# A change to a kernel

A Trainium2 kernel in raw Bass. Each change is traced through the code before it is run; then its result is given, and at the end why.

## The inputs

The reference program's inputs, by name, type and shape:

~~~text
x: float32 [8, 64, 512]
ctx_1024: float32 [8, 1601, 512]
L0_xattn_Wq: float32 [512, 512]
L0_xattn_bq: float32 [512]
L0_xattn_Wk: float32 [512, 512]
L0_xattn_bk: float32 [512]
L0_xattn_Wv: float32 [512, 512]
L0_xattn_bv: float32 [512]
L0_attn_Wq: float32 [512, 512]
L0_attn_Wk: float32 [512, 512]
L0_attn_Wv: float32 [512, 512]
L0_attn_gq: float32 [32]
L0_attn_gk: float32 [32]
L0_attn_Wo: float32 [512, 512]
L0_attn_bo: float32 [512]
L0_attn_ln_w: float32 [512]
L0_attn_ln_b: float32 [512]
L0_ffn_gate_w: float32 [8, 512]
L0_ffn_w_gate: float32 [8, 256, 512]
L0_ffn_w_up: float32 [8, 256, 512]
L0_ffn_w_down: float32 [8, 512, 256]
~~~

## The kernel

This version passes the check below. Parts that the changes do not touch are left out, as marked.

~~~python
from contextlib import ExitStack
import concourse.bass as bass
from concourse import mybir
B, S, D = 8, 64, 512
KEYS = 1601
P = 128
DC = D // P
PAIRS = B // 2
FULL = KEYS // P
TAIL = KEYS - FULL * P
KT = FULL + 1
GT = 2
GROUPS = -(-KT // GT)
CHUNKS = [(0, 4), (4, 8), (8, FULL), (FULL, KT)]
NCH = len(CHUNKS)
HEADS, HD = 16, 32
HPC = P // HD
THRESH, SHARP = 0.29514, 15.0
EPS = 1e-5
NORM_EPS = 1e-12
E, I = 8, 256
IC = I // P
SLOTS = P
EROWS = 512
MAXR = -(-EROWS // SLOTS)
OWN = 2
NVEC = 4
ROWV = 2 * D + 2 * HD
STEPS = ("sum", "on", "y", "norm", "a2", "v", "q", "graw", "k", "kT", "turn", "align0", "align1", "gT", "col", "o", "hnorm", "h", "route", "rank")
BY_SCORES = {0: ("sum",), 1: ("on",), 2: ("y",), 3: ("norm",), 4: ("a2",), 5: ("v",), 6: ("q", "graw", "k"), 7: ("kT",), 8: ("turn",),
             10: ("align0", "align1"), 12: ("gT",), 13: ("col",)}
BY_MAX = ("o",)
BY_SUMS = {1: ("hnorm", "h"), 2: ("route",), 3: ("rank",)}
LAST_SCORES = {0: ("sum",), 1: ("on",), 2: ("y",), 3: ("norm",), 5: ("a2",), 6: ("v",), 8: ("q", "graw")}
LAST_MAX = ("k",)
LAST_SUMS = {0: ("kT",), 2: ("turn",)}
_B, _L = PAIRS - 2, PAIRS - 1
ENDING = ((_L, "sum"), (_B, "align0"), (_B, "align1"), (_L, "on"), (_B, "gT"), (_B, "col"), (_L, "y"), (_L, "norm"), (_B, "o"),
# ... lines 39 to 41 left out
MAX_AT = {5: 0, 9: 1, 13: 2}
MOVES = KT + NCH // 2
AFTER = dict(zip(STEPS, STEPS[1:] + ("end",)))
LINKS = {"sum": 1, "y": 2, "q": 1, "k": 1, "o": 2, "route": 5, "rank": 2}
LINK_AT = {}
ATT_LINKS = 0
# ... lines 48 to 50 left out
LINK_AT["end"] = ATT_LINKS
SOFT_LINKS = NCH + 2
COUNT_LINKS = 3
ROUND_LINKS = 3 + E
def program(nc, A):
    f32, f16, i32 = mybir.dt.float32, mybir.dt.float16, mybir.dt.int32
    ALU, ACT, AX = mybir.AluOpType, mybir.ActivationFunctionType, mybir.AxisListType
    scale = float(D) ** -0.5
    ctx = ExitStack()
    with ctx:
        def sb(name, shape, dt=f32):
            return ctx.enter_context(nc.sbuf_tensor(name + "_sb", shape, dt))
        def sem(name):
            return ctx.enter_context(nc.semaphore(name))
        CTX = sb("CTX", [P, 2 * KT * D])
        ctxb = CTX[:, :].rearrange("p (k t d) -> p k t d", k=2, t=KT)
        CT = sb("CT", [P, 2 * 2 * DC * GT * P])
        ctxT = CT[:, :].rearrange("p (a k c n) -> p a k c n", a=2, k=2, c=DC)
        iotaS = CT[:, 0:E * SLOTS]
        PR = sb("PR", [P, KEYS + KT * P])
        prow = PR[:, 0:KEYS]
        probs = PR[:, KEYS:KEYS + KT * P].rearrange("p (t q) -> p t q", t=KT)
        pick = PR[:, 0:PAIRS * E * SLOTS // 2].bitcast(f16).rearrange("p (a n) -> p a n", a=PAIRS)
        QK = sb("QK", [P, DC * B * S])
        qk = QK[:, :].rearrange("p (c n) -> p c n", c=DC)
# ... lines 76 to 78 left out
        WV = sb("WV", [P, DC * D])
        wv = WV[:, :].rearrange("p (c n) -> p c n", c=DC)
        AW = sb("AW", [P, 3 * DC * D])
        awq, awk, awv = (AW[:, i * DC * D:(i + 1) * DC * D].rearrange("p (c n) -> p c n", c=DC) for i in range(3))
        AO = sb("AO", [P, DC * D])
        awo = AO[:, :].rearrange("p (c n) -> p c n", c=DC)
        WQK = sb("WQK", [P, 2 * DC * D])
        wq = WQK[:, 0:DC * D].rearrange("p (c n) -> p c n", c=DC)
# ... lines 87 to 89 left out
        XW = DC * 2 * I + IC * D
        FF = sb("FF", [P, OWN * XW])
        xall = AW[:, 0:PAIRS * D].rearrange("p (a d) -> p a d", a=PAIRS)
        xn = AW[:, PAIRS * D:2 * PAIRS * D].rearrange("p (a d) -> p a d", a=PAIRS)
        xnT = AW[:, 2 * PAIRS * D:3 * PAIRS * D].rearrange("p (c n) -> p c n", c=DC)
        qpT = AO[:, :].rearrange("p (c n) -> p c n", c=DC)
# ... lines 96 to 102 left out
        def tile(name):
            return sb(name, [P, D])
        qcur = sb("qcur", [P, DC, P])
# ... lines 106 to 117 left out
        vec = sb("vec", [P, NVEC, DC])
# ... lines 119 to 121 left out
        before = sb("before", [P, P], f16)
        ones16 = sb("ones16", [P, P], f16)
        token = sb("token", [P, PAIRS], f16)
# ... lines 125 to 130 left out
        call = sb("call", [P, PAIRS])
        ccur = sb("ccur", [P, 1])
# ... lines 133 to 142 left out
        onehot = sb("onehot", [P, E], f16)
        onesum = sb("onesum", [P, E], f16)
        slot = sb("slot", [P, PAIRS])
        cnt = sb("cnt", [P, 16])
# ... lines 147 to 149 left out
        tok = sb("tok", [SLOTS, 3, E])
        idxg = sb("idxg", [SLOTS, E], i32)
        idxs = sb("idxs", [SLOTS, E], i32)
        def bank(name, n=1):
            return ctx.enter_context(nc.psum_tensor(name, [P, n * 512], f32))
        TR = [bank("TR0"), bank("TR1")]
        SC = bank("SC", 3)
        ST = bank("ST")
        AB = [bank("A0"), bank("A1")]
        def is_last(p):
            return isinstance(p, int) and p == PAIRS - 1
        def places_of(p):
            if is_last(p):
                return x1_l, vs_l, rawT_l, normT_l, XR_l, TR[0], TR[1]
            return x1_own, vs_own, rawT_own, normT_own, XR_own, AB[0], AB[1]
        def gate_up(e):
            return AB[e % 2][:, 0:2 * IC * SLOTS].rearrange("p (m n) -> p m n", m=2 * IC)
        chunk_scores = [SC[:, lo * P:hi * P] for lo, hi in CHUNKS[:-1]] + [ST[:, 0:TAIL]]
        down_bank = [SC[:, 0:D], SC[:, D:2 * D]]
        scratch = nc.dram_tensor("rows", (B * S, 2 * D), f32, kind="Internal").ap()
        names = """passed x_in0 x_in1 wq_in wkT_in vec_in rowv_in wv_in aq_in ak_in av_in awo_in gwT_in
            half_made part_made const_made bias_made ln0_eps ln0_pow xn_made xnT_turned xnT_act xnT_dve
            qp_made qp_moved qk_made qk_moved c_made c_moved gmul gred masks_zeroed
            qcur_made turned0 turned1 moved0 moved1 scored shift_made exp_made pv_chunk rsum_made on_made on_turned pvt_made
            x_loaded xbv_made y_made x1_made x1b_made var1 pow1
            a2_made ratio_made a2_turned rawT_made normT_made v_made v_moved q_made q_sq ssq powq qh_made
            k_made k_sq ssk powk k_moved graw_made graw_moved gates_made vp_made q_turned qmask_act qmask_dve
            k_turned kT_made al_made scaled_made res_made resbd_made col_made gq_made gq_turned gqT_made cgT_made
            o_made x2_made var3 pow3 h_made h_turned hT_made lg_made top_made en_made hot_made
            xr_made xr_free rank_made sum_hot slot_made iota_made count_made rounds_made
            pick_made tok_made idx_made x_turned xT_moved gu_made gate_made act_made y2_made yout_made
            pro_chain soft_chain att_chain round_chain""".split()
        s = {n: sem(n) for n in names}
        s_ctx = [[sem(f"ctx_in{k}{c}") for c in range(NCH)] for k in range(2)]
# ... lines 184 to 187 left out
        def earlier(eng, name, n):
            if not isinstance(n, int) or n > 0:
                eng.wait_ge(s[name], n)
        def earlier_last(eng, name, n):
            if isinstance(n, int) and n > 0:
                eng.wait_ge(s[name], n)
        def settle(eng):
            eng.sem_inc(s["passed"], 1)
        def turned_bank(bank):
            return bank[:, :].rearrange("p (c n) -> p c n", c=DC)
        def move_keys(eng, copy, p, k, t):
            if t >= KT:
                return
            grp, w = t // GT, P if t < FULL else TAIL
            eng.wait_ge(s[f"turned{k}"], MOVES * p + t + 1)
            earlier(eng, "scored", GROUPS * p + (grp - 1 if grp else 0))
            copy(ctxT[:, grp % 2, k, :, (t % GT) * P:(t % GT) * P + w], turned_bank(TR[k])[:, :, 0:w]).then_inc(s[f"moved{k}"], 1)
        def move_numerators(eng, copy, p, c):
            lo, hi = CHUNKS[c]
            w = P if c < NCH - 1 else TAIL
            eng.wait_ge(s[f"turned{c % 2}"], MOVES * p + KT + c // 2 + 1)
            copy(probs[0:w, lo:hi, :], TR[c % 2][0:w, 0:(hi - lo) * P].rearrange("p (t q) -> p t q", q=P)).then_inc(s[f"moved{c % 2}"], 1)
        @block.sync
        def _(sp):
            def load_ctx(b, k, c):
                lo, hi = CHUNKS[c]
                if c < NCH - 1:
                    src = A["ctx"][bass.ds(b, 1), 0:FULL * P, :].rearrange("a (p t) d -> p (a t) d", t=FULL)[:, lo:hi, :]
                    sp.dma_start(ctxb[:, k, lo:hi, :], src).then_inc(s_ctx[k][c], 16)
                else:
                    src = A["ctx"][bass.ds(b, 1), FULL * P:KEYS, :].rearrange("a p d -> p (a d)")
                    sp.dma_start(ctxb[0:TAIL, k, FULL, :], src).then_inc(s_ctx[k][c], 16)
            def load_pair(p):
                for c in range(NCH):
                    earlier(sp, "pv_chunk", NCH * (p - 1) + c + 1)
                    for k in range(2):
                        load_ctx(2 * p + k, k, c)
            def load_weight(dst, name, signal):
                sp.dma_start(dst, A[name].rearrange("(c p) n -> p c n", p=P)).then_inc(s[signal], 16)
            def load_expert(e):
                sp.dma_start(wgu[e], A["wgu"][e]).then_inc(s_w[e], 16)
                sp.dma_start(wdn[e], A["wdn"][e]).then_inc(s_w[e], 16)
            def load_x(p):
                earlier(sp, "x1_made", p)
                sp.dma_start(xrow[:, :], A["x"][bass.ds(p * P, P), :]).then_inc(s["x_loaded"], 16)
            def store_rows(p):
                sp.wait_ge(s["xr_made"], p + 1)
                sp.dma_start(scratch[bass.ds(p * P, P), :], places_of(p)[4][:, :]).then_inc(s["xr_free"], 16)
            sp.sem_inc(s["xr_free"], 16)
            for i in range(2):
                sp.dma_start(xall[:, 2 * i:2 * i + 2, :], A["x"][2 * i * P:(2 * i + 2) * P, :].rearrange("(a p) d -> p a d", p=P)).then_inc(s[f"x_in{i}"], 16)
            load_weight(wq, "wq", "wq_in")
            load_weight(wkT, "wkT", "wkT_in")
            load_x(0)
            load_pair(0)
            load_weight(wv, "wv", "wv_in")
            sp.wait_ge(s["qk_made"], DC)
            sp.wait_ge(s["c_made"], 1)
            load_weight(awq, "awq", "aq_in")
            load_weight(awk, "awk", "ak_in")
            load_weight(awv, "awv", "av_in")
            load_weight(awo, "awo", "awo_in")
            load_pair(1)
            for e in range(OWN):
                load_expert(e)
            with sp.Fori(1, PAIRS - 1) as p:
                load_x(p)
                load_pair(p + 1)
                store_rows(p - 1)
            load_x(PAIRS - 1)
            sp.wait_ge(s["pv_chunk"], NCH * PAIRS)
            for e in range(OWN, OWN + 4):
                load_expert(e)
            sp.wait_ge(s["y_made"], PAIRS)
            load_expert(OWN + 4)
            sp.wait_ge(s["col_made"], PAIRS)
            load_expert(E - 1)
            store_rows(PAIRS - 2)
            store_rows(PAIRS - 1)
            sp.wait_ge(s["xr_free"], 16 * PAIRS + 16)
        @block.gpsimd
        def _(pool):
# ... lines 270 to 286 left out
            g.iota(token[:], pattern=[[P, PAIRS]], base=1, channel_multiplier=1,
                   allow_small_or_imprecise_dtypes=True).then_inc(s["const_made"], 1)
            pool.dma_start(vec[:], A["vec"]).then_inc(s["vec_in"], 16)
            pool.dma_start(rowv[:], A["rowv"].partition_broadcast(P)).then_inc(s["rowv_in"], 16)
            pool.dma_start(gwT[:], A["gwT"]).then_inc(s["gwT_in"], 16)
            for i in range(2):
                pool.wait_ge(s["ln0_eps"], i + 1)
                g.tensor_tensor(rstd[:, 2 * i:2 * i + 2], rstd[:, 2 * i:2 * i + 2], nhalf[:, 0:2], ALU.pow).then_inc(s["ln0_pow"], 1)
            def pair_inputs(p):
                pool.wait_ge(s["qk_moved"], DC)
                pool.wait_ge(s["c_moved"], 1)
                earlier(pool, "scored", GROUPS * p)
                earlier(pool, "shift_made", p)
                g.tensor_copy(qcur[:], qk[:, :, bass.ds(p * P, P)]).then_inc(s["qcur_made"], 1)
                g.tensor_copy(ccur[:], call[:, bass.ds(p, 1)]).then_inc(s["qcur_made"], 1)
            def add_bv(p):
                pool.wait_ge(s["x_loaded"], 16 * p + 16)
                g.tensor_tensor(xrow[:], xrow[:], bv, ALU.add).then_inc(s["xbv_made"], 1)
            def attention(p, step):
                x1, vs, rawT, normT, XR, A0, A1 = places_of(p)
                if step == "norm":
                    pool.wait_ge(s["half_made"], 3)
                    pool.wait_ge(s["var1"], 3 * p + 3)
                    g.tensor_tensor(rstd[:, 0:3], rstd[:, 0:3], halves[:], ALU.pow).then_inc(s["pow1"], 1)
                elif step == "a2":
                    pool.wait_ge(s["a2_made"], p + 1)
                    g.tensor_tensor(x1[:, :], x1[:, :], bo, ALU.add).then_inc(s["x1b_made"], 1)
                elif step == "q":
                    pool.wait_ge(s["ssq"], p + 1)
                    g.tensor_tensor(rn[:, 0:HEADS], ss[:, 0:HEADS], nhalf[:, 0:HEADS], ALU.pow).then_inc(s["powq"], 1)
                elif step == "k":
                    pool.wait_ge(s["ssk"], p + 1)
                    g.tensor_tensor(rn[:, HEADS:], ss[:, HEADS:], nhalf[:, HEADS:], ALU.pow).then_inc(s["powk"], 1)
                elif step == "turn":
                    pool.wait_ge(s["gates_made"], p + 1)
                    pool.wait_ge(s["v_moved"], p + 1)
                    v3 = vs[:, :].rearrange("p (h d) -> p h d", h=HEADS)
                    g.tensor_tensor(v3, v3, gates[:, HEADS:].unsqueeze(2).to_broadcast([P, HEADS, HD]), ALU.mult).then_inc(s["vp_made"], 1)
                elif step == "hnorm":
                    pool.wait_ge(s["var3"], p + 1)
                    g.tensor_tensor(rstd[:, 3:4], rstd[:, 3:4], nhalf[:, 0:1], ALU.pow).then_inc(s["pow3"], 1)
                elif step == "rank":
                    pool.wait_ge(s["rank_made"], p + 1)
                    g.tensor_tensor(onesum[:], onesum[:], onehot[:], ALU.add).then_inc(s["sum_hot"], 1)
            pair_inputs(0)
            pool.wait_ge(s["rowv_in"], 16)
            pool.wait_ge(s["aq_in"], 16)
            pool.wait_ge(s["ak_in"], 16)
            for n in range(2 * DC):
# ... lines 336 to 338 left out
                if n >= 2:
                    pool.wait_ge(s["gred"], n - 1)
                g.tensor_tensor((sq, kh)[n % 2][:, :].rearrange("p (h d) -> p h d", h=HEADS), w, gv, ALU.mult).then_inc(s["gmul"], 1)
            pool.wait_ge(s["qk_made"], DC)
            g.memset(WQK[:], 0.0).then_inc(s["masks_zeroed"], 1)
            with pool.Fori(1, PAIRS - 1) as p:
                pair_inputs(p)
                add_bv(p - 1)
                for step in STEPS:
                    attention(p - 1, step)
            pair_inputs(PAIRS - 1)
            add_bv(PAIRS - 2)
            for step in STEPS[:STEPS.index("turn") + 1]:
                attention(PAIRS - 2, step)
            add_bv(PAIRS - 1)
            pool.wait_ge(s["scored"], GROUPS * PAIRS)
            g.iota(iotaS.rearrange("p (e i) -> p e i", e=E), pattern=[[EROWS, E], [1, SLOTS]], base=0, **loose).then_inc(s["iota_made"], 1)
            for p, step in ENDING:
                attention(p, step)
            pool.wait_ge(s["rounds_made"], 1)
            nr = pool.value_load(rounds[0:1, 0:1], min_val=1, max_val=MAXR)
            pool.wait_ge(s["xr_free"], 16 * PAIRS + 16)
            with pool.Fori(0, nr) as r:
                pool.wait_ge(s["idx_made"], 2 * r + 2)
                settle(pool)
                for e in range(E):
                    g.indirect_dma_start(out=got[e], out_offset=None, in_=scratch[:, :],
                                         in_offset=bass.IndirectOffsetOnAxis(ap=idxg[:, e:e + 1], axis=0)).then_inc(s_got[e], 16)
                for e in range(E):
                    pool.wait_ge(s["yout_made"], E * r + e + 1)
                    settle(pool)
                    g.indirect_dma_start(out=A["out"][:, :], out_offset=bass.IndirectOffsetOnAxis(ap=idxs[:, e:e + 1], axis=0),
                                         in_=yout[e % 2][0:SLOTS, :], in_offset=None,
                                         bounds_check=B * S - 1, oob_is_err=False).then_inc(s_stored[e % 2], 16)
                for i in range(2):
                    pool.wait_ge(s_stored[i], 16 * (E // 2) * (r + 1))
                settle(pool)
        @block.scalar
        def _(act):
            a = nc.scalar
            for t in range(0, PAIRS, 2):
                act.wait_ge(s["xnT_turned"], t + 1)
                a.copy(xnT[:, :, t * P:(t + 1) * P], turned_bank(TR[0])).then_inc(s["xnT_act"], 1)
            act.wait_ge(s["vec_in"], 16)
            for m in range(DC):
                act.wait_ge(s["qp_made"], m + 1)
                a.activation(qpT[:, m, :], AB[m % 2][:, :], ACT.Identity, bias=vec[:, 0, m:m + 1]).then_inc(s["qp_moved"], 1)
            for m in range(DC):
                act.wait_ge(s["qk_made"], m + 1)
                a.copy(qk[:, m, :], AB[m % 2][:, :]).then_inc(s["qk_moved"], 1)
            act.wait_ge(s["c_made"], 1)
            a.copy(call[:], ST[:, 0:PAIRS]).then_inc(s["c_moved"], 1)
            def exponentials(p):
                act.wait_ge(s["shift_made"], p + 1)
                earlier(act, "pv_chunk", NCH * p)
                for c, (lo, hi) in enumerate(CHUNKS):
                    keys = slice(lo * P, min(hi * P, KEYS))
                    a.activation(prow[:, keys], chunk_scores[c], ACT.Exp, bias=mx[:, NCH + 2:NCH + 3], scale=scale,
                                 accum_out=esum[:, c:c + 1]).then_inc(s["exp_made"], 1)
            def attention(p, step):
                x1, vs, rawT, normT, XR, A0, A1 = places_of(p)
                if step == "sum":
                    act.wait_ge(s["rsum_made"], p + 1)
                    act.wait_ge(s["pv_chunk"], NCH * (p + 1))
                    a.activation(on[:], ST[:, :], ACT.Identity, scale=esum[:, NCH + 1:NCH + 2]).then_inc(s["on_made"], 1)
                elif step == "on":
                    act.wait_ge(s["on_turned"], p + 1)
                    a.copy(rawT[:, :, :], turned_bank(A1)).then_inc(s["pvt_made"], 1)
                elif step == "a2":
                    act.wait_ge(s["a2_turned"], p + 1)
                    a.copy(rawT[:, :, :], turned_bank(A1)).then_inc(s["rawT_made"], 1)
                elif step == "v":
                    act.wait_ge(s["v_made"], p + 1)
                    act.wait_ge(s["ratio_made"], p + 1)
                    a.activation(vs[:, :], A0[:, :], ACT.Identity, scale=ratio[:, 0:1]).then_inc(s["v_moved"], 1)
                elif step == "q":
                    act.wait_ge(s["q_made"], p + 1)
                    a.activation(sq[:], A1[:, :], ACT.Square).then_inc(s["q_sq"], 1)
                elif step == "k":
                    act.wait_ge(s["k_made"], p + 1)
                    a.copy(kh[:], A0[:, :]).then_inc(s["k_moved"], 1)
                    act.wait_ge(s["ssq"], p + 1)
                    a.activation(sq[:], A0[:, :], ACT.Square).then_inc(s["k_sq"], 1)
                elif step == "graw":
                    act.wait_ge(s["graw_made"], p + 1)
                    a.copy(graw[:], ST[:, 0:2 * HEADS]).then_inc(s["graw_moved"], 1)
                elif step == "kT":
                    act.wait_ge(s["k_turned"], p + 1)
                    a.copy(rawT[:, :, :], turned_bank(A0)).then_inc(s["kT_made"], 1)
                elif step == "turn":
                    act.wait_ge(s["q_turned"], p + 1)
                    for j in range(2):
                        q = slice(HD * j, HD * (j + 1))
                        a.copy(qmask[q, :, j, :], turned_bank(A1)[q, :, :]).then_inc(s["qmask_act"], 1)
                    act.wait_ge(s["gates_made"], p + 1)
                    a.copy(gq[:, :].rearrange("p (h d) -> p h d", h=HEADS),
                           gates[:, 0:HEADS].unsqueeze(2).to_broadcast([P, HEADS, HD])).then_inc(s["gq_made"], 1)
                elif step in ("align0", "align1"):
                    half = int(step[-1])
                    act.wait_ge(s["scaled_made"], 2 * p + half + 1)
                    a.activation(res[:, 2 * half:2 * half + 2, :], res[:, 2 * half:2 * half + 2, :], ACT.Tanh,
                                 scale=SHARP / 2, bias=tbias[:, 0:1]).then_inc(s["res_made"], 1)
                elif step == "gT":
                    act.wait_ge(s["gq_turned"], p + 1)
                    a.copy(gqT, turned_bank(A1)).then_inc(s["gqT_made"], 1)
                elif step == "h":
                    act.wait_ge(s["h_turned"], p + 1)
                    a.copy(normT[:, :, :], turned_bank(A1)).then_inc(s["hT_made"], 1)
                elif step == "route":
                    act.wait_ge(s["top_made"], p + 1)
                    a.activation(sm[:, 2:3], sm[:, 0:1], ACT.Exp, scale=-1.0).then_inc(s["en_made"], 1)
            act.wait_ge(s["bias_made"], 1)
            for t in range(KT):
                move_keys(act, a.copy, 0, 0, t)
            exponentials(0)
            for c in range(0, NCH, 2):
                move_numerators(act, a.copy, 0, c)
            def pair(p, by_scores, by_max, by_sums):
# ... lines 457 to 485 left out
        def _(dve):
            v = nc.vector
            def linker(name, base):
                n = [0]
                def step(ins, settled=False):
                    n[0] += 1
                    ins.then_inc(s[name], 1)
                    dve.wait_ge(s[name], base + n[0])
                    if settled:
                        settle(dve)
                return step, n
# ... lines 497 to 510 left out
                v.tensor_copy(xnT[:, :, t * P:(t + 1) * P], turned_bank(TR[1])).then_inc(s["xnT_dve"], 1)
            def maximum(p, c):
                link, _ = linker("soft_chain", SOFT_LINKS * p + c)
                dve.wait_ge(s["scored"], GROUPS * p + min(CHUNKS[c][1] // GT, GROUPS - 1) + (c == NCH - 1))
                link(v.tensor_reduce(mx[:, c:c + 1], chunk_scores[c], AX.X, ALU.max))
            def shift(p):
                maximum(p, NCH - 1)
                link, n = linker("soft_chain", SOFT_LINKS * p + NCH)
                link(v.tensor_reduce(mx[:, NCH:NCH + 1], mx[:, 0:NCH], AX.X, ALU.max))
                dve.wait_ge(s["qcur_made"], 2 * p + 2)
                link(v.tensor_tensor(mx[:, NCH + 1:NCH + 2], mx[:, NCH:NCH + 1], ccur[:], ALU.add))
                v.tensor_scalar(mx[:, NCH + 2:NCH + 3], mx[:, NCH + 1:NCH + 2], ccur[:, 0:1], -scale, ALU.subtract, ALU.mult).then_inc(s["shift_made"], 1)
                assert n[0] + NCH == SOFT_LINKS
            def heads(x):
                return x[:, :].rearrange("p (h d) -> p h d", h=HEADS)
            links_made = [ATT_LINKS * (PAIRS - 2)]
            def attention(p, step):
                x1, vs, rawT, normT, XR, A0, A1 = places_of(p)
                def start(k):
                    return linker("att_chain", links_made[0] if isinstance(p, int) else ATT_LINKS * p + LINK_AT[k])
                def statistics(link, x, i):
                    link(v.bn_stats(st[:, i, :], x), settled=True)
                    link(v.bn_aggr(mv[:, i, :], st[:, i, :]))
# ... lines 534 to 620 left out
                elif step == "rank":
                    dve.wait_ge(s["rank_made"], p + 1)
                    link(v.tensor_tensor(rt[:, 1, :], A1[:, 0:E], ebase[:], ALU.add))
                    link(v.tensor_tensor(rt[:, 1, :], rt[:, 1, :], onehot[:], ALU.mult))
                    v.tensor_reduce(slot[:, bass.ds(p, 1)], rt[:, 1, :], AX.X, ALU.add).then_inc(s["slot_made"], 1)
                    dve.wait_ge(s["sum_hot"], p + 1)
                assert LINK_AT[step] + n[0] == LINK_AT[AFTER[step]]
                if isinstance(p, int):
                    links_made[0] += n[0]
            def choose(i):
                v.tensor_scalar(pick[:, i, :], iotaS, slot[:, i:i + 1], None, ALU.is_equal).then_inc(s["pick_made"], 1)
            dve.wait_ge(s["const_made"], 8)
            dve.wait_ge(s["vec_in"], 16)
# ... lines 634 to 668 left out
            for p, step in ENDING:
# ... lines 670 to 676 left out
                elif (p, step) == (PAIRS - 1, "hnorm"):
                    dve.wait_ge(s["slot_made"], PAIRS - 1)
                    choose(PAIRS - 2)
            dve.wait_ge(s["slot_made"], PAIRS)
            choose(PAIRS - 1)
            link, n = linker("round_chain", 0)
            dve.wait_ge(s["count_made"], 1)
            link(v.tensor_reduce(cnt[:, 0:1], AB[0][:, 0:E], AX.X, ALU.max))
            link(v.tensor_scalar(cnt[:, 2:2 + MAXR - 1], limits[:], cnt[:, 0:1], None, ALU.is_lt))
            link(v.tensor_reduce(cnt[:, 1:2], cnt[:, 2:2 + MAXR - 1], AX.X, ALU.add))
            v.tensor_scalar(rounds[0:1, 0:1], cnt[0:1, 1:2], 1.0, None, ALU.add).then_inc(s["rounds_made"], 1)
            assert n[0] == COUNT_LINKS
            dve.wait_ge(s["rounds_made"], 1)
            nr = dve.value_load(rounds[0:1, 0:1], min_val=1, max_val=MAXR)
            with dve.Fori(0, nr) as r:
                link, n = linker("round_chain", COUNT_LINKS + ROUND_LINKS * r)
                dve.wait_ge(s["tok_made"], r + 1)
                link(v.tensor_scalar(tok[:, 0, :], ST[0:SLOTS, 0:E], 0.0, 2.0 * B * S, ALU.is_equal, ALU.mult))
                v.tensor_scalar(idxg[:], ST[0:SLOTS, 0:E], -1.0, 0.0, ALU.add, ALU.max).then_inc(s["idx_made"], 1)
                link(v.tensor_scalar(tok[:, 1, :], ST[0:SLOTS, 0:E], -1.0, None, ALU.add))
                v.tensor_tensor(idxs[:], tok[:, 0, :], tok[:, 1, :], ALU.add).then_inc(s["idx_made"], 1)
                dve.wait_ge(s["pick_made"], PAIRS * r + PAIRS)
                link(v.tensor_scalar(slot[:], slot[:], float(-SLOTS), None, ALU.add))
                def move_x(e):
                    dve.wait_ge(s["x_turned"], E * r + e + 1)
                    if e >= 2:
                        dve.wait_ge(s["gu_made"], E * r + e - 1)
                    v.tensor_copy(xsT[:, e % 2, :, :], TR[e % 2][:, 0:DC * SLOTS].rearrange("p (c n) -> p c n", c=DC)).then_inc(s["xT_moved"], 1)
                def finish(e):
                    dve.wait_ge(s["y2_made"], E * r + e + 1)
                    if e >= 2:
                        dve.wait_ge(s_stored[e % 2], 16 * ((E // 2) * r + e // 2))
                    v.tensor_tensor(yout[e % 2][0:SLOTS, :], down_bank[e % 2][0:SLOTS, :], got[e][:, D:], ALU.add).then_inc(s["yout_made"], 1)
# ... lines 710 to 726 left out
        def _(pe):
            t_ = nc.tensor
            pe.wait_ge(s["const_made"], 8)
            def turn_rows(bank, rows, n, w=P):
                for c in range(DC):
                    last = t_.transpose(bank[:, c * w:c * w + n], rows[:, c * P:(c + 1) * P], ident[0:n, 0:n])
                return last
            def project(bank, left, right):
                for c in range(DC):
                    last = t_.matmul(bank[:, :], left[:, c, :], right[:, c, :], start=(c == 0), stop=(c == DC - 1))
                return last
            for t in range(PAIRS):
                pe.wait_ge(s["xn_made"], t + 1)
                earlier(pe, ("xnT_act", "xnT_dve")[t % 2], t // 2)
                turn_rows(TR[t % 2], xn[:, t, :], P).then_inc(s["xnT_turned"], 1)
            pe.wait_ge(s["wq_in"], 16)
            pe.wait_ge(s["xnT_act"], PAIRS // 2)
            pe.wait_ge(s["xnT_dve"], PAIRS // 2)
            for m in range(DC):
                earlier(pe, "qp_moved", m - 1)
                for c in range(DC):
                    last = t_.matmul(AB[m % 2][:, :], wq[:, c, m * P:(m + 1) * P], xnT[:, c, :], start=(c == 0), stop=(c == DC - 1))
                last.then_inc(s["qp_made"], 1)
            pe.wait_ge(s["wkT_in"], 16)
            pe.wait_ge(s["qp_moved"], DC)
            for m in range(DC):
                earlier(pe, "qk_moved", m - 1)
                for c in range(DC):
                    last = t_.matmul(AB[m % 2][:, :], wkT[:, c, m * P:(m + 1) * P], qpT[:, c, :], start=(c == 0), stop=(c == DC - 1))
                last.then_inc(s["qk_made"], 1)
            pe.wait_ge(s["vec_in"], 16)
            for p in range(PAIRS):
                for c in range(DC):
                    last = t_.matmul(ST[:, p:p + 1], qpT[:, c, p * P:(p + 1) * P], vec[:, 1, c:c + 1], start=(c == 0), stop=(c == DC - 1))
            last.then_inc(s["c_made"], 1)
            def turn_keys(p, t):
                if t >= KT:
                    return
                w = P if t < FULL else TAIL
                for k in range(2):
                    for c, (lo, _) in enumerate(CHUNKS):
                        if t == lo:
                            pe.wait_ge(s_ctx[k][c], 16 * p + 16)
                    earlier(pe, f"moved{k}", MOVES * p + t)
                    turn_rows(TR[k], ctxb[0:w, k, t, :], w, P).then_inc(s[f"turned{k}"], 1)
            def score(p, grp, half):
                lo, n = grp * GT, GT * P if grp < GROUPS - 1 else TAIL
                if half == 0:
                    for k in range(2):
                        pe.wait_ge(s[f"moved{k}"], MOVES * p + min(lo + GT, KT))
                    if grp == 0:
                        pe.wait_ge(s["qcur_made"], 2 * p + 2)
                        earlier(pe, "exp_made", NCH * p)
                    if grp == GROUPS - 1:
                        earlier(pe, "graw_moved", p)
                        if isinstance(p, int) and p == 0:
                            pe.wait_ge(s["c_moved"], 1)
                out = SC[:, lo * P:lo * P + n] if grp < GROUPS - 1 else ST[:, 0:n]
                for c in range(2 * half, 2 * half + 2):
                    for k in range(2):
# ... lines 787 to 790 left out
            def turn_numerators(p, c):
                lo, hi = CHUNKS[c]
                pe.wait_ge(s["exp_made"], NCH * p + c + 1)
                pe.wait_ge(s[f"moved{c % 2}"], MOVES * p + KT + c // 2)
                for t in range(lo, hi):
                    w = P if t < FULL else TAIL
                    last = t_.transpose(TR[c % 2][0:w, (t - lo) * P:(t - lo + 1) * P], prow[:, t * P:t * P + w], ident[:, :])
                last.then_inc(s[f"turned{c % 2}"], 1)
            def weigh(p, c):
                lo, hi = CHUNKS[c]
                pe.wait_ge(s[f"moved{c % 2}"], MOVES * p + KT + c // 2 + 1)
                if c == 0:
                    pe.wait_ge(s["exp_made"], NCH * (p + 1))
                for t in range(lo, hi):
                    w = P if t < FULL else TAIL
                    for k in range(2):
                        q = slice(k * S, (k + 1) * S)
                        last = t_.matmul(ST[q, :], probs[0:w, t, q], ctxb[0:w, k, t, :], start=(t == 0), stop=(t == KT - 1))
                last.then_inc(s["pv_chunk"], 1)
            def attention(p, step):
# ... lines 811 to 880 left out
                elif step == "rank":
                    pe.wait_ge(s["hot_made"], p + 1)
                    earlier_last(pe, "sum_hot", p)
                    t_.matmul(A1[:, 0:E], before[:], onehot[:], start=True, stop=False)
                    t_.matmul(A1[:, 0:E], ones16[:], onesum[:], start=False, stop=True).then_inc(s["rank_made"], 1)
            def scores(p, by_scores):
                turn_keys(p, 0)
                turn_keys(p, 1)
                for u in range(2 * GROUPS):
                    for step in by_scores.get(u, ()):
                        attention(p - 1, step)
                    turn_keys(p, GT + u)
                    score(p, u // 2, u % 2)
            def sums(p, by_max, by_sums):
                for step in by_max:
                    attention(p - 1, step)
                turn_numerators(p, 0)
                for c in range(NCH):
                    if c + 1 < NCH:
                        turn_numerators(p, c + 1)
                    for step in by_sums.get(c, ()):
                        attention(p - 1, step)
                    weigh(p, c)
            scores(0, {})
            sums(0, (), {})
            with pe.Fori(1, PAIRS - 1) as p:
                scores(p, BY_SCORES)
                sums(p, BY_MAX, BY_SUMS)
            scores(PAIRS - 1, LAST_SCORES)
            sums(PAIRS - 1, LAST_MAX, LAST_SUMS)
            for p, step in ENDING:
                attention(p, step)
            pe.wait_ge(s["sum_hot"], PAIRS)
            pe.wait_ge(s["slot_made"], PAIRS)
            t_.matmul(AB[0][:, 0:E], ones16[:], onesum[:], start=True, stop=True).then_inc(s["count_made"], 1)
            pe.wait_ge(s["rounds_made"], 1)
            nr = pe.value_load(rounds[0:1, 0:1], min_val=1, max_val=MAXR)
            with pe.Fori(0, nr) as r:
                pe.wait_ge(s["pick_made"], PAIRS * r + PAIRS)
                for e in range(E):
                    for i in range(PAIRS):
                        last = t_.matmul(ST[0:SLOTS, e:e + 1], pick[:, i, e * SLOTS:(e + 1) * SLOTS], token[:, i:i + 1],
                                         start=(i == 0), stop=(i == PAIRS - 1))
                last.then_inc(s["tok_made"], 1)
                def turn_x(e):
                    pe.wait_ge(s_got[e], 16 * r + 16)
                    if e >= 2:
                        pe.wait_ge(s["xT_moved"], E * r + e - 1)
                    turn_rows(TR[e % 2], got[e], SLOTS, SLOTS).then_inc(s["x_turned"], 1)
                def down(e):
                    pe.wait_ge(s["act_made"], E * r + e + 1)
                    if e >= 2:
                        pe.wait_ge(s["yout_made"], E * r + e - 1)
                    for c in range(IC):
                        last = t_.matmul(down_bank[e % 2][0:SLOTS, :], hact[:, e % 2, c, :], wdn[e][:, c, :],
                                         start=(c == 0), stop=(c == IC - 1))
                    last.then_inc(s["y2_made"], 1)
                turn_x(0)
                for e in range(E):
                    if e + 1 < E:
                        turn_x(e + 1)
                    pe.wait_ge(s_w[e], 32)
                    pe.wait_ge(s["xT_moved"], E * r + e + 1)
                    if e >= 2:
                        pe.wait_ge(s["act_made"], E * r + e - 1)
                    for m in range(2 * IC):
                        for c in range(DC):
# ... lines 948 to 953 left out
def kernel(**inputs):
# ... lines 955 to 958 left out
    def column(v):
        return v.reshape(DC, P).T
# ... lines 961 to 975 left out
    A = {k: nc.dram_tensor(k, v.shape, mybir.dt.from_np(v.dtype), kind="ExternalInput").ap() for k, v in arrays.items()}
    A["out"] = nc.dram_tensor("out", (B * S, D), mybir.dt.float32, kind="ExternalOutput").ap()
# ... lines 978 to 981 left out
~~~

## The check

Each version is built for the chip and then run in the instruction-level simulator with its race detector on. The run must end, and the outputs must be finite and agree with the reference within bounds. A version can fail by a data race, a semaphore race, a deadlock, NaN or inf, wrong values, a read of memory that it has not written, or a refusal by the build. The simulator fills memory that was never written with NaN and refuses most reads of bytes that still belong to an earlier tile.

## Change 1, to the kernel above

~~~diff
--- before.py
+++ after.py
@@ -51,7 +51,7 @@
 LINK_AT["end"] = ATT_LINKS
 SOFT_LINKS = NCH + 2
 COUNT_LINKS = 3
-ROUND_LINKS = 3 + E
+ROUND_LINKS = 4 + E
 def program(nc, A):
     f32, f16, i32 = mybir.dt.float32, mybir.dt.float16, mybir.dt.int32
     ALU, ACT, AX = mybir.AluOpType, mybir.ActivationFunctionType, mybir.AxisListType
@@ -170,14 +170,14 @@
         names = """passed x_in0 x_in1 wq_in wkT_in vec_in rowv_in wv_in aq_in ak_in av_in awo_in gwT_in
             half_made part_made const_made bias_made ln0_eps ln0_pow xn_made xnT_turned xnT_act xnT_dve
             qp_made qp_moved qk_made qk_moved c_made c_moved gmul gred masks_zeroed
-            qcur_made turned0 turned1 moved0 moved1 scored shift_made exp_made pv_chunk rsum_made on_made on_turned pvt_made
+            qcur_made ccur_made turned0 turned1 moved0 moved1 scored shift_made exp_made pv_chunk rsum_made on_made on_turned pvt_made
             x_loaded xbv_made y_made x1_made x1b_made var1 pow1
             a2_made ratio_made a2_turned rawT_made normT_made v_made v_moved q_made q_sq ssq powq qh_made
             k_made k_sq ssk powk k_moved graw_made graw_moved gates_made vp_made q_turned qmask_act qmask_dve
             k_turned kT_made al_made scaled_made res_made resbd_made col_made gq_made gq_turned gqT_made cgT_made
             o_made x2_made var3 pow3 h_made h_turned hT_made lg_made top_made en_made hot_made
             xr_made xr_free rank_made sum_hot slot_made iota_made count_made rounds_made
-            pick_made tok_made idx_made x_turned xT_moved gu_made gate_made act_made y2_made yout_made
+            pick_made tok_made idxg_made idxs_made x_turned xT_moved gu_made gate_made act_made y2_made yout_made
             pro_chain soft_chain att_chain round_chain""".split()
         s = {n: sem(n) for n in names}
         s_ctx = [[sem(f"ctx_in{k}{c}") for c in range(NCH)] for k in range(2)]
@@ -241,11 +241,12 @@
             load_x(0)
             load_pair(0)
             load_weight(wv, "wv", "wv_in")
-            sp.wait_ge(s["qk_made"], DC)
-            sp.wait_ge(s["c_made"], 1)
+            sp.wait_ge(s["qp_made"], 2 * DC)
             load_weight(awq, "awq", "aq_in")
             load_weight(awk, "awk", "ak_in")
             load_weight(awv, "awv", "av_in")
+            sp.wait_ge(s["qk_made"], DC)
+            sp.wait_ge(s["c_made"], 1)
             load_weight(awo, "awo", "awo_in")
             load_pair(1)
             for e in range(OWN):
@@ -292,13 +293,14 @@
             for i in range(2):
                 pool.wait_ge(s["ln0_eps"], i + 1)
                 g.tensor_tensor(rstd[:, 2 * i:2 * i + 2], rstd[:, 2 * i:2 * i + 2], nhalf[:, 0:2], ALU.pow).then_inc(s["ln0_pow"], 1)
-            def pair_inputs(p):
+            def pair_queries(p):
                 pool.wait_ge(s["qk_moved"], DC)
+                earlier(pool, "scored", GROUPS * p)
+                g.tensor_copy(qcur[:], qk[:, :, bass.ds(p * P, P)]).then_inc(s["qcur_made"], 1)
+            def pair_bias(p):
                 pool.wait_ge(s["c_moved"], 1)
-                earlier(pool, "scored", GROUPS * p)
                 earlier(pool, "shift_made", p)
-                g.tensor_copy(qcur[:], qk[:, :, bass.ds(p * P, P)]).then_inc(s["qcur_made"], 1)
-                g.tensor_copy(ccur[:], call[:, bass.ds(p, 1)]).then_inc(s["qcur_made"], 1)
+                g.tensor_copy(ccur[:], call[:, bass.ds(p, 1)]).then_inc(s["ccur_made"], 1)
             def add_bv(p):
                 pool.wait_ge(s["x_loaded"], 16 * p + 16)
                 g.tensor_tensor(xrow[:], xrow[:], bv, ALU.add).then_inc(s["xbv_made"], 1)
@@ -325,10 +327,10 @@
                 elif step == "hnorm":
                     pool.wait_ge(s["var3"], p + 1)
                     g.tensor_tensor(rstd[:, 3:4], rstd[:, 3:4], nhalf[:, 0:1], ALU.pow).then_inc(s["pow3"], 1)
-                elif step == "rank":
+                elif step == "rank" and not is_last(p):
                     pool.wait_ge(s["rank_made"], p + 1)
                     g.tensor_tensor(onesum[:], onesum[:], onehot[:], ALU.add).then_inc(s["sum_hot"], 1)
-            pair_inputs(0)
+            pair_queries(0)
             pool.wait_ge(s["rowv_in"], 16)
             pool.wait_ge(s["aq_in"], 16)
             pool.wait_ge(s["ak_in"], 16)
@@ -341,12 +343,15 @@
                 g.tensor_tensor((sq, kh)[n % 2][:, :].rearrange("p (h d) -> p h d", h=HEADS), w, gv, ALU.mult).then_inc(s["gmul"], 1)
             pool.wait_ge(s["qk_made"], DC)
             g.memset(WQK[:], 0.0).then_inc(s["masks_zeroed"], 1)
+            pair_bias(0)
             with pool.Fori(1, PAIRS - 1) as p:
-                pair_inputs(p)
+                pair_queries(p)
+                pair_bias(p)
                 add_bv(p - 1)
                 for step in STEPS:
                     attention(p - 1, step)
-            pair_inputs(PAIRS - 1)
+            pair_queries(PAIRS - 1)
+            pair_bias(PAIRS - 1)
             add_bv(PAIRS - 2)
             for step in STEPS[:STEPS.index("turn") + 1]:
                 attention(PAIRS - 2, step)
@@ -359,12 +364,14 @@
             nr = pool.value_load(rounds[0:1, 0:1], min_val=1, max_val=MAXR)
             pool.wait_ge(s["xr_free"], 16 * PAIRS + 16)
             with pool.Fori(0, nr) as r:
-                pool.wait_ge(s["idx_made"], 2 * r + 2)
+                pool.wait_ge(s["idxg_made"], r + 1)
                 settle(pool)
                 for e in range(E):
                     g.indirect_dma_start(out=got[e], out_offset=None, in_=scratch[:, :],
                                          in_offset=bass.IndirectOffsetOnAxis(ap=idxg[:, e:e + 1], axis=0)).then_inc(s_got[e], 16)
                 for e in range(E):
+                    if e == 0:
+                        pool.wait_ge(s["idxs_made"], r + 1)
                     pool.wait_ge(s["yout_made"], E * r + e + 1)
                     settle(pool)
                     g.indirect_dma_start(out=A["out"][:, :], out_offset=bass.IndirectOffsetOnAxis(ap=idxs[:, e:e + 1], axis=0),
@@ -376,18 +383,17 @@
         @block.scalar
         def _(act):
             a = nc.scalar
-            for t in range(0, PAIRS, 2):
-                act.wait_ge(s["xnT_turned"], t + 1)
-                a.copy(xnT[:, :, t * P:(t + 1) * P], turned_bank(TR[0])).then_inc(s["xnT_act"], 1)
             act.wait_ge(s["vec_in"], 16)
-            for m in range(DC):
-                act.wait_ge(s["qp_made"], m + 1)
-                a.activation(qpT[:, m, :], AB[m % 2][:, :], ACT.Identity, bias=vec[:, 0, m:m + 1]).then_inc(s["qp_moved"], 1)
+            for half in range(2):
+                act.wait_ge(s["xnT_turned"], 2 * half + 1)
+                a.copy(xnT[:, :, 2 * P * half:2 * P * half + P], turned_bank(TR[0])).then_inc(s["xnT_act"], 1)
+                for m in range(DC):
+                    act.wait_ge(s["qp_made"], DC * half + m + 1)
+                    a.activation(qpT[:, m, 2 * P * half:2 * P * (half + 1)], AB[m % 2][:, 0:2 * P], ACT.Identity,
+                                 bias=vec[:, 0, m:m + 1]).then_inc(s["qp_moved"], 1)
             for m in range(DC):
                 act.wait_ge(s["qk_made"], m + 1)
                 a.copy(qk[:, m, :], AB[m % 2][:, :]).then_inc(s["qk_moved"], 1)
-            act.wait_ge(s["c_made"], 1)
-            a.copy(call[:], ST[:, 0:PAIRS]).then_inc(s["c_moved"], 1)
             def exponentials(p):
                 act.wait_ge(s["shift_made"], p + 1)
                 earlier(act, "pv_chunk", NCH * p)
@@ -450,6 +456,8 @@
             act.wait_ge(s["bias_made"], 1)
             for t in range(KT):
                 move_keys(act, a.copy, 0, 0, t)
+            act.wait_ge(s["c_made"], 1)
+            a.copy(call[:], AB[0][:, 0:PAIRS]).then_inc(s["c_moved"], 1)
             exponentials(0)
             for c in range(0, NCH, 2):
                 move_numerators(act, a.copy, 0, c)
@@ -517,7 +525,7 @@
                 maximum(p, NCH - 1)
                 link, n = linker("soft_chain", SOFT_LINKS * p + NCH)
                 link(v.tensor_reduce(mx[:, NCH:NCH + 1], mx[:, 0:NCH], AX.X, ALU.max))
-                dve.wait_ge(s["qcur_made"], 2 * p + 2)
+                dve.wait_ge(s["ccur_made"], p + 1)
                 link(v.tensor_tensor(mx[:, NCH + 1:NCH + 2], mx[:, NCH:NCH + 1], ccur[:], ALU.add))
                 v.tensor_scalar(mx[:, NCH + 2:NCH + 3], mx[:, NCH + 1:NCH + 2], ccur[:, 0:1], -scale, ALU.subtract, ALU.mult).then_inc(s["shift_made"], 1)
                 assert n[0] + NCH == SOFT_LINKS
@@ -623,7 +631,8 @@
                     link(v.tensor_tensor(rt[:, 1, :], A1[:, 0:E], ebase[:], ALU.add))
                     link(v.tensor_tensor(rt[:, 1, :], rt[:, 1, :], onehot[:], ALU.mult))
                     v.tensor_reduce(slot[:, bass.ds(p, 1)], rt[:, 1, :], AX.X, ALU.add).then_inc(s["slot_made"], 1)
-                    dve.wait_ge(s["sum_hot"], p + 1)
+                    if not is_last(p):
+                        dve.wait_ge(s["sum_hot"], p + 1)
                 assert LINK_AT[step] + n[0] == LINK_AT[AFTER[step]]
                 if isinstance(p, int):
                     links_made[0] += n[0]
@@ -681,7 +690,7 @@
             choose(PAIRS - 1)
             link, n = linker("round_chain", 0)
             dve.wait_ge(s["count_made"], 1)
-            link(v.tensor_reduce(cnt[:, 0:1], AB[0][:, 0:E], AX.X, ALU.max))
+            link(v.tensor_reduce(cnt[:, 0:1], AB[1][:, 0:E], AX.X, ALU.max))
             link(v.tensor_scalar(cnt[:, 2:2 + MAXR - 1], limits[:], cnt[:, 0:1], None, ALU.is_lt))
             link(v.tensor_reduce(cnt[:, 1:2], cnt[:, 2:2 + MAXR - 1], AX.X, ALU.add))
             v.tensor_scalar(rounds[0:1, 0:1], cnt[0:1, 1:2], 1.0, None, ALU.add).then_inc(s["rounds_made"], 1)
@@ -691,10 +700,11 @@
             with dve.Fori(0, nr) as r:
                 link, n = linker("round_chain", COUNT_LINKS + ROUND_LINKS * r)
                 dve.wait_ge(s["tok_made"], r + 1)
-                link(v.tensor_scalar(tok[:, 0, :], ST[0:SLOTS, 0:E], 0.0, 2.0 * B * S, ALU.is_equal, ALU.mult))
-                v.tensor_scalar(idxg[:], ST[0:SLOTS, 0:E], -1.0, 0.0, ALU.add, ALU.max).then_inc(s["idx_made"], 1)
-                link(v.tensor_scalar(tok[:, 1, :], ST[0:SLOTS, 0:E], -1.0, None, ALU.add))
-                v.tensor_tensor(idxs[:], tok[:, 0, :], tok[:, 1, :], ALU.add).then_inc(s["idx_made"], 1)
+                link(v.tensor_reduce(tok[:, 2, :], ST[0:SLOTS, 0:PAIRS * E].rearrange("p (i e) -> p e i", i=PAIRS), AX.X, ALU.add))
+                v.tensor_scalar(idxg[:], tok[:, 2, :], -1.0, 0.0, ALU.add, ALU.max).then_inc(s["idxg_made"], 1)
+                link(v.tensor_scalar(tok[:, 0, :], tok[:, 2, :], 0.0, 2.0 * B * S, ALU.is_equal, ALU.mult))
+                link(v.tensor_scalar(tok[:, 1, :], tok[:, 2, :], -1.0, None, ALU.add))
+                v.tensor_tensor(idxs[:], tok[:, 0, :], tok[:, 1, :], ALU.add).then_inc(s["idxs_made"], 1)
                 dve.wait_ge(s["pick_made"], PAIRS * r + PAIRS)
                 link(v.tensor_scalar(slot[:], slot[:], float(-SLOTS), None, ALU.add))
                 def move_x(e):
@@ -735,30 +745,29 @@
                 for c in range(DC):
                     last = t_.matmul(bank[:, :], left[:, c, :], right[:, c, :], start=(c == 0), stop=(c == DC - 1))
                 return last
-            for t in range(PAIRS):
+            def turn_x0(t):
                 pe.wait_ge(s["xn_made"], t + 1)
                 earlier(pe, ("xnT_act", "xnT_dve")[t % 2], t // 2)
                 turn_rows(TR[t % 2], xn[:, t, :], P).then_inc(s["xnT_turned"], 1)
             pe.wait_ge(s["wq_in"], 16)
-            pe.wait_ge(s["xnT_act"], PAIRS // 2)
-            pe.wait_ge(s["xnT_dve"], PAIRS // 2)
-            for m in range(DC):
-                earlier(pe, "qp_moved", m - 1)
-                for c in range(DC):
-                    last = t_.matmul(AB[m % 2][:, :], wq[:, c, m * P:(m + 1) * P], xnT[:, c, :], start=(c == 0), stop=(c == DC - 1))
-                last.then_inc(s["qp_made"], 1)
+            for half in range(2):
+                for u in range(2):
+                    turn_x0(2 * half + u)
+                pe.wait_ge(s["xnT_act"], half + 1)
+                pe.wait_ge(s["xnT_dve"], half + 1)
+                for m in range(DC):
+                    earlier(pe, "qp_moved", DC * half + m - 1)
+                    for c in range(DC):
+                        last = t_.matmul(AB[m % 2][:, 0:2 * P], wq[:, c, m * P:(m + 1) * P], xnT[:, c, 2 * P * half:2 * P * (half + 1)],
+                                         start=(c == 0), stop=(c == DC - 1))
+                    last.then_inc(s["qp_made"], 1)
             pe.wait_ge(s["wkT_in"], 16)
-            pe.wait_ge(s["qp_moved"], DC)
+            pe.wait_ge(s["qp_moved"], 2 * DC)
             for m in range(DC):
                 earlier(pe, "qk_moved", m - 1)
                 for c in range(DC):
                     last = t_.matmul(AB[m % 2][:, :], wkT[:, c, m * P:(m + 1) * P], qpT[:, c, :], start=(c == 0), stop=(c == DC - 1))
                 last.then_inc(s["qk_made"], 1)
-            pe.wait_ge(s["vec_in"], 16)
-            for p in range(PAIRS):
-                for c in range(DC):
-                    last = t_.matmul(ST[:, p:p + 1], qpT[:, c, p * P:(p + 1) * P], vec[:, 1, c:c + 1], start=(c == 0), stop=(c == DC - 1))
-            last.then_inc(s["c_made"], 1)
             def turn_keys(p, t):
                 if t >= KT:
                     return
@@ -775,12 +784,10 @@
                     for k in range(2):
                         pe.wait_ge(s[f"moved{k}"], MOVES * p + min(lo + GT, KT))
                     if grp == 0:
-                        pe.wait_ge(s["qcur_made"], 2 * p + 2)
+                        pe.wait_ge(s["qcur_made"], p + 1)
                         earlier(pe, "exp_made", NCH * p)
                     if grp == GROUPS - 1:
                         earlier(pe, "graw_moved", p)
-                        if isinstance(p, int) and p == 0:
-                            pe.wait_ge(s["c_moved"], 1)
                 out = SC[:, lo * P:lo * P + n] if grp < GROUPS - 1 else ST[:, 0:n]
                 for c in range(2 * half, 2 * half + 2):
                     for k in range(2):
@@ -883,6 +890,9 @@
                     earlier_last(pe, "sum_hot", p)
                     t_.matmul(A1[:, 0:E], before[:], onehot[:], start=True, stop=False)
                     t_.matmul(A1[:, 0:E], ones16[:], onesum[:], start=False, stop=True).then_inc(s["rank_made"], 1)
+                    if is_last(p):
+                        t_.matmul(AB[1][:, 0:E], ones16[:], onesum[:], start=True, stop=False)
+                        t_.matmul(AB[1][:, 0:E], ones16[:], onehot[:], start=False, stop=True).then_inc(s["count_made"], 1)
             def scores(p, by_scores):
                 turn_keys(p, 0)
                 turn_keys(p, 1)
@@ -902,26 +912,33 @@
                         attention(p - 1, step)
                     weigh(p, c)
             scores(0, {})
+            pe.wait_ge(s["vec_in"], 16)
+            for p in range(PAIRS):
+                for c in range(DC):
+                    last = t_.matmul(AB[0][:, p:p + 1], qpT[:, c, p * P:(p + 1) * P], vec[:, 1, c:c + 1], start=(c == 0), stop=(c == DC - 1))
+            last.then_inc(s["c_made"], 1)
             sums(0, (), {})
             with pe.Fori(1, PAIRS - 1) as p:
                 scores(p, BY_SCORES)
                 sums(p, BY_MAX, BY_SUMS)
             scores(PAIRS - 1, LAST_SCORES)
             sums(PAIRS - 1, LAST_MAX, LAST_SUMS)
+            def find_tokens(r, i):
+                pe.wait_ge(s["pick_made"], PAIRS * r + i + 1)
+                for e in range(E):
+                    last = t_.matmul(ST[0:SLOTS, i * E + e:i * E + e + 1], pick[:, i, e * SLOTS:(e + 1) * SLOTS], token[:, i:i + 1],
+                                     start=True, stop=True)
+                if i == PAIRS - 1:
+                    last.then_inc(s["tok_made"], 1)
             for p, step in ENDING:
                 attention(p, step)
-            pe.wait_ge(s["sum_hot"], PAIRS)
-            pe.wait_ge(s["slot_made"], PAIRS)
-            t_.matmul(AB[0][:, 0:E], ones16[:], onesum[:], start=True, stop=True).then_inc(s["count_made"], 1)
+                if (p, step) == (PAIRS - 1, "route"):
+                    for i in range(PAIRS - 1):
+                        find_tokens(0, i)
+            find_tokens(0, PAIRS - 1)
             pe.wait_ge(s["rounds_made"], 1)
             nr = pe.value_load(rounds[0:1, 0:1], min_val=1, max_val=MAXR)
             with pe.Fori(0, nr) as r:
-                pe.wait_ge(s["pick_made"], PAIRS * r + PAIRS)
-                for e in range(E):
-                    for i in range(PAIRS):
-                        last = t_.matmul(ST[0:SLOTS, e:e + 1], pick[:, i, e * SLOTS:(e + 1) * SLOTS], token[:, i:i + 1],
-                                         start=(i == 0), stop=(i == PAIRS - 1))
-                last.then_inc(s["tok_made"], 1)
                 def turn_x(e):
                     pe.wait_ge(s_got[e], 16 * r + 16)
                     if e >= 2:
@@ -939,6 +956,10 @@
                 for e in range(E):
                     if e + 1 < E:
                         turn_x(e + 1)
+                    if e >= E - PAIRS:
+                        if e == E - PAIRS:
+                            pe.wait_ge(s["idxs_made"], r + 1)
+                        find_tokens(r + 1, e - (E - PAIRS))
                     pe.wait_ge(s_w[e], 32)
                     pe.wait_ge(s["xT_moved"], E * r + e + 1)
                     if e >= 2:
~~~

### Trace

1. The hunks in order:
- `ROUND_LINKS` goes to 4 + E.
- `ccur_made` is added, and `idx_made` is split into `idxg_made` and `idxs_made`.
- SP loads AW after `qp_made` reaches 8. The AO load still waits for `qk_made` and `c_made`.
- Pool's `pair_inputs` splits into `pair_queries` and `pair_bias`, the last `sum_hot` goes, and the gather and scatter waits are split.
- ACT handles qp in two halves, and the c copy moves after the pair-0 key moves and reads AB[0].
- DVE: `shift` waits `ccur_made`, count is read from AB[1], and tokens are reduced from ST[:, 0:32] into tok[:, 2].
- PE: qp in halves, c in AB[0] after `scores(0)`, count in AB[1] inside the last rank, and `find_tokens` pulled forward.

2. Round links. The new body links the reduce, tok 0, tok 1 and the slot update, which makes four. The E others lie in unprinted lines that the diff leaves alone. 4 + E matches.

3. qp by halves, PE. half 0: `turn_x0(0)` fills TR[0] and `turn_x0(1)` fills TR[1], then PE waits `xnT_act` 1 and `xnT_dve` 1. The matmuls write AB[m%2][:, 0:256] with `earlier(pe, "qp_moved", DC * half + m - 1)`. For half 0 these are none, none, 1, 2. For half 1 they are 3, 4, 5, 6. AB[0] at half 1, m=0 was last filled at m=2, whose move is the third, so 3 is the right value. `turn_x0(2)` waits `xnT_act` 1 and `turn_x0(3)` waits `xnT_dve` 1, which frees TR. ACT waits `xnT_turned` 1 and then 3, copying columns 0 and 256, and its `qp_made` waits run 1..8. DVE copies t=1 and t=3 as before. Can ACT and PE block each other? Of ACT, PE's second turns need `xnT_act` 1 and, through the half-0 groups ahead of them, `qp_moved` 2, both given before ACT waits `xnT_turned` 3. No cycle.

4. AW reload. xall, xn and xnT are the three thirds of AW. `sp.wait_ge(s["qp_made"], 2 * DC)` needs all eight groups, each behind the xnT copies, behind the transposes, behind `xn_made` 1..4. All three old tenants are finished. qpT in AO is still read by qk and c, and `awo` loads only after `qk_made` 4 and `c_made` 1. That order holds.

5. Can SP waiting for the later `c_made` starve `scores(0)`? `load_pair(0)` is issued earlier, and `scores(0)` needs qcur and moved keys. Neither needs `awo` or pair 1.

6. c in AB[0]. The last earlier reader is ACT's `qk_moved` 3. PE passes `qcur_made` 1 in `scores(0)`, which Pool gives after `qk_moved` 4, so the write is ordered. The next writers of AB[0] are the steps for pair 0 in the first loop trip. Before them PE waits `exp_made` in `turn_numerators(0, 0)`. That follows `shift_made`, then `ccur_made`, then `c_moved`. The read of AB[0] is therefore finished. The removed `c_moved` wait in `score` guarded ST, which c no longer uses.

7. Is there a cycle around `ccur_made`? ACT reaches its c copy after KT key moves, and PE reaches c after the scores those moves feed. `pair_bias(0)` now sits after Pool's `gmul` loop, which waits `gred` up to 6. If DVE issued its `gred` reductions only after `shift(0)`, DVE and Pool would block each other. The DVE prologue and pair-0 order are in left-out lines. The printed lines show no such order, so this remains an open risk.

8. Split counts. qcur: PE waits p+1, and Pool rewrites it after `scored` GROUPS*p. ccur: DVE waits `ccur_made` p+1, and Pool rewrites after `shift_made` p, whose op is the last reader of ccur. Each semaphore has one producer and increments once per pair.

9. Last rank. PE waits `hot_made` 4 and `sum_hot` 3; Pool gives exactly three. For the last pair A1 is TR[1], and count goes to AB[1] as onesum plus the last onehot, the same sum as before. The previous reader of AB[1] is DVE's rank of pair 2, whose read is linked before it makes `hot_made` 4. No later printed wait asks for `sum_hot` 4: the PE one is removed and the DVE one is skipped by `if not is_last(p)`.

10. The second matmul of the count accumulates with `start=False` in the same eight columns right after `start=True`. The PSUM page of the Trainium skill says bits are cleared per bank and quadrant by the first matmul and added to after, and no other group opens in AB[1] between. The rank group in TR[1] is another bank.

11. `find_tokens(0, i)` for i = 0..2 after (3, "route") on PE waits `pick_made` 1, 2, 3. DVE's `choose(2)` is issued at its (3, "hnorm"), which precedes route, so the wait can be met. Does route keep its logits in ST? That branch is left out. But `BY_SUMS` runs route between `weigh` calls that accumulate one open group in ST over all its columns; a start there would ruin that group by the written-bits rule. Logits in ST would break the passing version, so ST is free by then. The ST tenants of pair 3 all feed the chain that route waits on.

12. ST layout. Column i*8+e runs over 0..31, each `start=True, stop=True`. Clearing bits leaves the data, and no later matmul adds to it. DVE reduces the view `p e i` over i into tok[:, 2, :], shape [128, 8], inside `tok` [SLOTS, 3, E]. One PSUM input, SBUF output: legal for DVE. The four-way sum equals the old accumulation. idxg, tok 0 and tok 1 read tok 2 after its link; idxs reads both linked rows.

13. Next-round tokens. At e=4 PE waits `idxs_made` r+1, after DVE's ST read, and then writes ST. At e=7 `tok_made` becomes r+2; by then PE has passed `s_got[7]`, so every gather of round r has finished with idxg. In round r+1 DVE rewrites idxs, and the printed lines show no store wait ahead of that write in either version; with one round it cannot occur. The Pool scatter waits `idxs_made` r+1 before its first use.

14. At e=4 PE waits `pick_made` 4(r+1)+1 ahead of the gate matmuls of expert 4. DVE must issue `choose(0)` of the new round without needing expert 4. Its calls are in left-out lines. A call after `finish(4)` would be a cycle even in the first round; one in the first half of the experts is safe. The choice of the last four experts on PE fits early calls, but the lines are not printed.

15. `choose(i)` of the new round overwrites pick while the old one could be read. DVE has passed `tok_made` r+1, and the Trainium skill says matmuls complete in program order, so all 32 reads are over. The reverse, reading pick half made, is closed by the wait on i+1.

16. turn_x(1) of round 0 writes TR[1], which DVE read for the last rank. The removed `slot_made` wait is replaced by `pick_made` 4, which DVE gives after `slot_made` 4. gate_up in AB[1] comes after `rounds_made`, behind the count read.

17. Weighing: no fault stands on the printed lines. The riskiest new access is the early token write into ST, closed against its reader by `pe.wait_ge(s["idxs_made"], r + 1)`. The remaining danger is a deadlock from the unseen placement of `gred` or `choose`. The forecast is a pass.

Verdict before the run: it passes the check (chance of passing: 77 in 100).

### Result

The version passed the check.

## Why change 1 passed

A near version failed with a data race:

~~~text
RaceCondition: Single-core race (core 0)
WRITE(onesum_sb) without proper synchronization with prior op READ(onesum_sb) which is PE instruction #1213, but this WRITE is only synchronized with PE instructions through #1212.
Prior Instruction I-2965 :  PE Matmult out=[dt.float32@A1_set:[[512, 128], [1, 8]]] in=[dt.float16@onesum_sb_set:[[8, 128], [1, 8]], dt.float16@ones16_sb_set:[[128, 128], [1, 128]]] start_tensor_calc=True stop_tensor_calc=False tile_size=(128, 128) tile_position=(0, 0) 
[cut]
~~~

From that version to this one:

~~~diff
--- before.py
+++ after.py
@@ -328,5 +328,5 @@
                     pool.wait_ge(s["var3"], p + 1)
                     g.tensor_tensor(rstd[:, 3:4], rstd[:, 3:4], nhalf[:, 0:1], ALU.pow).then_inc(s["pow3"], 1)
-                elif step == "rank":
+                elif step == "rank" and not is_last(p):
                     pool.wait_ge(s["rank_made"], p + 1)
                     g.tensor_tensor(onesum[:], onesum[:], onehot[:], ALU.add).then_inc(s["sum_hot"], 1)
@@ -632,5 +632,6 @@
                     link(v.tensor_tensor(rt[:, 1, :], rt[:, 1, :], onehot[:], ALU.mult))
                     v.tensor_reduce(slot[:, bass.ds(p, 1)], rt[:, 1, :], AX.X, ALU.add).then_inc(s["slot_made"], 1)
-                    dve.wait_ge(s["sum_hot"], p + 1)
+                    if not is_last(p):
+                        dve.wait_ge(s["sum_hot"], p + 1)
                 assert LINK_AT[step] + n[0] == LINK_AT[AFTER[step]]
                 if isinstance(p, int):
~~~

The easiest place to break was `onesum` in the last pair's "rank" step. `rank_made` is incremented by the second rank matmul. The new count matmul, `t_.matmul(AB[1][:, 0:E], ones16[:], onesum[:], start=True, stop=False)`, comes after it on PE, so `rank_made` does not cover that read of `onesum`.

In the near version Pool, released by `pool.wait_ge(s["rank_made"], p + 1)`, adds `onehot` into `onesum` for pair 3 as well. The message names this collision: a write of `onesum_sb`, ordered only through PE #1212, against the read by #1213, a matmul into bank A1 with start True and stop False. That is the first count matmul. #1212 is likely the matmul that increments `rank_made`.

`elif step == "rank" and not is_last(p):` removes the fourth add. The third is ordered by `earlier_last(pe, "sum_hot", p)`, which waits for 3. The count still includes pair 3, because the second count matmul adds `onehot` directly. `if not is_last(p):` on DVE goes with it: a wait for `sum_hot` 4 could never be met (not run).

The rule comes from the message and the code: a write must be ordered after every earlier read, and an increment covers no later matmul. The kernel before the change counted after `pe.wait_ge(s["sum_hot"], PAIRS)`, so no add remained.

On a chip. No chip run of this version is shown, and a pass in the simulator leaves that open.

The trace in hindsight. The forecast was right. Step 9 decided it: "Pool gives exactly three", with the count taken from `onesum` plus the last `onehot`. It checked the sum and the waits but did not say that a fourth add would race with the count's read, and step 17 ranked the token write into ST as riskiest. One clause is too broad: step 13 says that the printed lines show no store wait ahead of the rewrite of `idxs`. The printed `finish(e)` waits on `s_stored` for `e >= 2`, which covers the stores of experts 0 to 5 of a round; only those of experts 6 and 7 have no printed wait.

The pass settles, for the simulator, the doubts over `gred` in step 7 and over the early `choose` calls in step 14. Steps 2, 7, 11 and 14, and the producer of `hot_made` in step 9, rested on left-out lines. Step 13's doubt, narrowed to the stores of experts 6 and 7, also stands in the kernel before the change; whether unseen lines close it, or a second round ran, is not printed.

To carry over. When a new matmul reads a buffer after the matmul whose increment releases that buffer's writer, check that the writer no longer runs then or waits for the new read; if its increment is dropped, drop the waits for it too.
